# A change to a kernel

A Trainium2 kernel in raw Bass. Each change is traced through the code before it is run; then its result is given, and at the end why.

## The inputs

The reference program's inputs, by name, type and shape:

~~~text
L0_attn_x: float32 [8, 256, 128]
L0_attn_Wq: float32 [128, 128]
L0_attn_Wk: float32 [128, 128]
L0_attn_Wv: float32 [128, 128]
L0_attn_Wo: float32 [128, 128]
L0_attn_lq1: float32 [8]
L0_attn_lk1: float32 [8]
L0_attn_lq2: float32 [8]
L0_attn_lk2: float32 [8]
L0_ffn_Wr: float32 [128, 8]
L0_ffn_br: float32 [8]
L0_ffn_W1: float32 [8, 128, 512]
L0_ffn_b1: float32 [8, 512]
L0_ffn_g1: float32 [8, 512]
L0_ffn_be1: float32 [8, 512]
L0_ffn_W2: float32 [8, 512, 128]
L0_ffn_b2: float32 [8, 128]
L0_ffn_g2: float32 [8, 128]
L0_ffn_be2: float32 [8, 128]
~~~

## The kernel

This version passes the check below. Parts that the changes do not touch are left out, as marked.

~~~python
from contextlib import ExitStack
import math
import concourse.bass as bass
from concourse import mybir
F32 = mybir.dt.float32
BF16 = mybir.dt.bfloat16
I32 = mybir.dt.int32
U32 = mybir.dt.uint32
ALU = mybir.AluOpType
ACT = mybir.ActivationFunctionType
X = mybir.AxisListType.X
P = 128
BATCH, SEQ, DIM = 8, 256, 128
TOK = BATCH * SEQ
TT = TOK // P
NE, TOPK, FF = 8, 2, 512
FC = FF // P
SLOT_TILES = TOPK * TOK // P + NE - 1
EPS = 1e-5
BIG = 3.0e38
HEADS, HD, SUB = 8, 8, 16
VD = DIM // HEADS
# ... lines 23 to 29 stand in the diff
    def __call__(self, ins):
        ins.then_inc(self.sem, 1)
        self.n += 1
        self.eng.wait_ge(self.sem, self.n)
class LoopSteps:
    def __init__(self, eng, sem):
        self.eng, self.sem, self.base, self.n = eng, sem, 0, 0
    def start(self, base):
        self.base, self.n = base, 0
    def __call__(self, ins):
        ins.then_inc(self.sem, 1)
        self.n += 1
        self.eng.wait_ge(self.sem, self.base + self.n)
def build(nc, x, Wq, Wk, Wv, Wo, lq1, lk1, lq2, lk2, Wr, br, W1, b1, g1, be1, W2, b2, g2, be2, out, stages=("f1", "at", "f2")):
    with ExitStack() as ctx:
        def sb(name, shape, dt=F32):
            return ctx.enter_context(nc.sbuf_tensor(name, shape, dt))
        def sem(name):
            return ctx.enter_context(nc.semaphore(name))
        bank = [ctx.enter_context(nc.psum_tensor(f"bank{i}", [P, 512], F32)) for i in range(3)]
        quad = ctx.enter_context(nc.psum_tensor("quad", [P, 4, 512], F32))
        bank += [quad[:, i, :] for i in range(4)]
        bank.append(ctx.enter_context(nc.psum_tensor("bank7", [P, 512], F32)))
        xn_dram = nc.dram_tensor("xn_scratch", [TOK, DIM], F32).ap()
        y_dram = nc.dram_tensor("y_scratch", [SLOT_TILES * P, DIM], F32).ap()
        xs = sb("xs", [P, TT, DIM])
        xn = sb("xn", [P, TT, DIM])
# ... lines 57 to 70 left out
        ident = sb("ident", [P, P])
# ... lines 72 to 74 left out
        before = sb("before", [P, P], BF16)
# ... lines 76 to 93 left out
        gate = sb("gate", [P, TOPK, TT])
# ... lines 95 to 99 left out
        tri = sb("tri", [P, NE, NE])
        rank = sb("rank", [P, TT, NE])
        posf = sb("posf", [P, TOPK * TT])
        posi = sb("posi", [P, TOPK * TT], I32)
# ... lines 104 to 110 stand in the diff
        slot_t = sb("slot_t", [P, 40])
        slot_u = sb("slot_u", [P, 40], U32)
        ecmp = sb("ecmp", [1, 40, NE])
        eidf = sb("eidf", [1, 40])
# ... lines 115 to 124 left out
        st2 = sb("st2", [P, 2, 6])
        mv2 = sb("mv2", [P, 2, 2])
        sd2 = sb("sd2", [P, 2, 1])
# ... lines 128 to 134 stand in the diff
        s_ld_w1 = sem("s_ld_w1")
        s_bc = sem("s_bc")
        s_ld_a = sem("s_ld_a")
# ... lines 138 to 151 left out
        ident16 = sb("ident16", [P, P], BF16)
        mask_q = sb("mask_q", [P, P], BF16)
        mask_k = sb("mask_k", [P, P], BF16)
        neg_half = sb("neg_half", [P, 32])
        wrow = sb("wrow", [P, 4, DIM])
        wqkvo = sb("wqkvo", [P, 4, DIM])
# ... lines 158 to 161 left out
        neg_lam = sb("neg_lam", [P, 1])
        ast = sb("ast", [P, 2, 6])
        amv = sb("amv", [P, 2, 2])
        ave = sb("ave", [P, 2])
        ars = sb("ars", [P, 2])
        axn = sb("axn", [P, 2, DIM])
        axT = sb("axT", [P, 2 * P])
        qk = sb("qk", [P, 2, 2, DIM])
        part = sb("part", [P, 3, 2, 2 * DIM], BF16)
        q6 = sb("q6", [P, 2 * SUB, SLOTS, HD], BF16)
        k6 = sb("k6", [P, 2 * SUB, SLOTS, HD], BF16)
        vaug = sb("vaug", [P, 2, HEADS, VD + 1])
        kT = sb("kT", [P, HEADS, 2 * P], BF16)
        qT = sb("qT", [P, HEADS, 2 * P], BF16)
        qmT = sb("qmT", [P, HEADS, 2 * P], BF16)
        mx = sb("mx", [P, 2 * SUB])
        mpart = sb("mpart", [P, 3, 2 * SUB], BF16)
        prob = sb("prob", [P, 2, 2, 3 * P])
        rsum = sb("rsum", [P, 2, SUB])
        ow = sb("ow", [P, 2, SUB, VD])
        od = sb("od", [P, 2, HEADS, VD])
# ... lines 183 to 195 stand in the diff
        def moe_sync(sp, S, last):
            sp.wait_ge(S["xn"], TT)
            sp.dma_start(xn_dram.rearrange("(t p) d -> p t d", p=P), xn[:]).then_inc(S["xnst"], 16)
            def store(n, i, u):
                sp.wait_ge(S["yf"], n + 1)
                sp.dma_start(y_dram[bass.ds(n * P, P), :], yo[:, u, :]).then_inc(S[f"yst{u}"], 16)
            with sp.Fori(0, (SLOT_TILES - 1) // 2) as i:
# ... lines 203 to 210 left out
        def moe_gpsimd(pool, S):
            pool.wait_ge(S["xnst"], 16)
            pool.wait_ge(S["slot"], 1)
            def gather(n, i, u):
                pool.indirect_dma_start(out=xg[:, u, :], out_offset=None, in_=xn_dram,
                                        in_offset=bass.IndirectOffsetOnAxis(ap=slot_u[:, n:n + 1] if isinstance(n, int) else slot_u[:, bass.ds(n, 1)], axis=0)
                                        ).then_inc(S[f"xg{u}"], 16)
            def finish(n, i, u):
                e = pool.value_load(eid[0:1, bass.ds(n, 1)], min_val=0, max_val=NE - 1)
                pool.wait_ge(S["yn"], n + 1)
                if not (isinstance(n, int) and n < 2):
                    pool.wait_ge(S[f"yst{u}"], i * 16)
                pool.tensor_tensor(yo[:, u, :], yn[:, u, :], g2b[:, bass.ds(e * DIM, DIM)], ALU.mult).then_inc(S["lpool"], 1)
                pool.wait_ge(S["lpool"], n + 1)
                pool.tensor_tensor(yo[:, u, :], yo[:, u, :], be2b[:, bass.ds(e * DIM, DIM)], ALU.add).then_inc(S["yf"], 1)
            pool.wait_ge(S["eid"], 1)
            for n in range(4):
                gather(n, 0, n)
            for n in range(SLOT_TILES):
                if n + 4 < SLOT_TILES:
                    pool.wait_ge(S["xTp"], n + 1)
                    gather(n + 4, 0, n % 4)
# ... lines 233 to 248 stand in the diff
            for g in range(4):
                act.wait_ge(S["xnTp"], g + 1)
                if g:
                    act.wait_ge(S["lgp"], g)
                act.copy(xnT[:], bank[g % 2][:].rearrange("p (a b) -> p a b", a=4)).then_inc(S["xnTc"], 1)
            act.wait_ge(S["top"], 1)
            act.activation(gden[:], mw[:], ACT.Exp).then_inc(S["gexp"], 1)
            def copy_xT(m, u):
                act.wait_ge(S["xTp"], m + 1)
                if not (isinstance(m, int) and m < 2):
                    act.wait_ge(S["h"], m - 1)
                act.copy(xT[:, u, :], bank[0][:, 0:P]).then_inc(S["xTc"], 1)
            def relu(m, u):
                act.wait_ge(S["h"], m + 1)
                if not (isinstance(m, int) and m < 2):
                    act.wait_ge(S["hTp"], m - 1)
                    act.wait_ge(S["bn"], m - 1)
                act.activation(hh[:, u, :], bank[1 + u][:], ACT.Relu).then_inc(S["relu"], 1)
# ... lines 267 to 272 left out
            def body(n, u, do_x=True, do_h=True, lag=True):
                act.wait_ge(S["hTp"], n + 1)
                if not (isinstance(n, int) and n < 2):
                    act.wait_ge(S["A"], n - 1)
# ... lines 277 to 286 stand in the diff
            relu(0, 0)
            sqrt1(0, 0)
            body(0, 0, lag=False)
            body(1, 1)
            with act.Fori(1, (SLOT_TILES - 3) // 2) as i:
                for u in range(2):
                    body(i * 2 + u, u)
            for n in range(SLOT_TILES - 3, SLOT_TILES):
                body(n, n % 2, do_x=n + 2 < SLOT_TILES, do_h=n + 1 < SLOT_TILES)
            sqrt2(SLOT_TILES - 1, (SLOT_TILES - 1) % 2)
        def moe_tensor(pe, S, first):
            pe.wait_ge(s_const, NCONST)
            for g in range(4):
# ... lines 300 to 302 left out
                for j in range(4):
                    last = pe.transpose(bank[g % 2][:, j * P:(j + 1) * P], xn[:, 4 * g + j, :], ident[:])
                last.then_inc(S["xnTp"], 1)
                pe.wait_ge(S["xnTc"], g + 1)
                for j in range(4):
                    t = 4 * g + j
                    last = pe.matmul(bank[2][:, t * NE:(t + 1) * NE], xnT[:, j, :], wrs[:], start=True, stop=True)
# ... lines 310 to 318 left out
            for t in range(TT):
                last = pe.matmul(bank[4][:, 0:NE], ones16[:], picked[:, t, :], start=(t == 0), stop=(t == TT - 1))
            last.then_inc(S["rankp"], 1)
            for c in range(TOPK * TT):
                if c % 8 == 0:
                    pe.wait_ge(S["oh"], c // 8 + 1)
                last = pe.matmul(bank[5][:, 0:80], oh_lo[:, c, :], oh_hi[:, c, :, :], start=(c == 0), stop=(c == TOPK * TT - 1))
# ... lines 326 to 380 left out
        def moe_vector(dve, S, step, first):
# ... lines 382 to 397 left out
            for k in range(TOPK):
                src = lg if k == 0 else lg2
# ... lines 400 to 407 left out
            dve.tensor_tensor(mw[:], m12[:, 1, :], m12[:, 0, :], ALU.subtract).then_inc(S["top"], 1)
# ... lines 409 to 412 left out
            step(dve.tensor_tensor(tri[:], e_lt[:], ntile[:, None, :].to_broadcast([P, NE, NE]), ALU.mult))
            step(dve.tensor_reduce(start[:], tri[:], X, ALU.add))
            step(dve.tensor_tensor(end[:], start[:], ntile[:], ALU.add))
            step(dve.scalar_tensor_tensor(rank[:], start[:, None, :].to_broadcast([P, TT, NE]), float(P),
                                          bank[3][:, 0:TT * NE].rearrange("p (a b) -> p a b", b=NE), ALU.mult, ALU.add))
            for k in range(TOPK):
# ... lines 419 to 425 stand in the diff
            for q in range(4):
                c = slice(8 * q, 8 * q + 8)
                step(dve.tensor_tensor(oh_lo[:, c, :], lo_f[:, c, None].to_broadcast([P, 8, P]),
                                       lo_iota[:, None, :].to_broadcast([P, 8, P]), ALU.is_equal))
                step(dve.tensor_tensor(oh_hi[:, c, 1, :], hi_f[:, c, None].to_broadcast([P, 8, 40]),
                                       tile_iota[:, None, :].to_broadcast([P, 8, 40]), ALU.is_equal))
                step(dve.tensor_tensor(oh_hi[:, c, 0, :], oh_hi[:, c, 1, :],
                                       tcol[:, c, None].to_broadcast([P, 8, 40]), ALU.mult))
                dve.tensor_scalar(oh_hi[:, c, 1, :], oh_hi[:, c, 1, :], row_id[:], None, ALU.mult).then_inc(S["oh"], 1)
# ... lines 435 to 444 left out
            dve.tensor_tensor(gate[:, 1, :], gate[:, 0, :], gden[:], ALU.mult).then_inc(S["gate"], 1)
            if first:
                weights_vector(dve, step)
            ls = LoopSteps(dve, S["lstep"])
            PER = 4
# ... lines 450 to 497 left out
            with dve.Fori(2, (SLOT_TILES - 1) // 2) as i:
                for u in range(2):
                    body(i * 2 + u, u)
# ... lines 501 to 646 stand in the diff
            dve.wait_ge(A["lame"], 1)
# ... lines 648 to 718 stand in the diff
            step(dve.tensor_tensor(b1lo[:], b1s[:], b1hi[:, 0, :], ALU.subtract))
            step(dve.tensor_copy(b1hi[:, 1, :], b1lo[:]))
            step(dve.tensor_tensor(b1lo[:], b1lo[:], b1hi[:, 1, :], ALU.subtract))
# ... lines 722 to 728 left out
            for h in range(2):
                dve.wait_ge(s_mean, h + 1)
                for a in range(4):
                    e = 4 * h + a
                    ins = dve.tensor_tensor(w2cv[:, e], w2cv[:, e],
# ... lines 734 to 737 left out
        def weights_tensor(pe):
            pe.wait_ge(s_colc, 1)
            pe.wait_ge(s_ld_w2, 16)
            for h in range(2):
                for a in range(4):
# ... lines 743 to 747 left out
                    last = pe.matmul(o, ones[0:1, :], b2row[:, e * DIM:(e + 1) * DIM], start=False, stop=True)
            last.then_inc(s_b2m, 1)
            w2cv = w2c[:].rearrange("p (a c d) -> p a c d", a=NE, c=FC)
            for h in range(2):
                pe.wait_ge(s_w2g, h + 1)
                for c in range(FC):
                    last = pe.matmul(bank[1 + h][:].rearrange("p (a d) -> p a d", d=DIM), mean_w[:],
# ... lines 755 to 757 left out
        hold = sb("hold", [1, 2])
        gpad = sb("gpad", [1, 2])
# ... lines 760 to 779 left out
        def _(pool):
            st = Steps(pool, s_pool)
# ... lines 782 to 793 left out
            pool.iota(first_w[:], pattern=[[-1, NE]], base=NE, **io).then_inc(s_const, 1)
            pool.iota(lo_iota[:], pattern=[[1, P]], base=0, **io).then_inc(s_const, 1)
            pool.iota(tile_iota[:], pattern=[[1, 40]], base=0, **io).then_inc(s_const, 1)
            pool.iota(tcol[:], pattern=[[0, TOPK], [1, TT]], base=0, **io).then_inc(s_const, 1)
            pool.iota(row_id[:], pattern=[[0, 1]], base=0, channel_multiplier=1, allow_small_or_imprecise_dtypes=True).then_inc(s_const, 1)
            pool.wait_ge(s_const, 10)
            st(pool.tensor_copy(ident16[:], ident[:]))
            st(pool.memset(mask_q[:], 0.0))
            pool.affine_select(out=mask_k[:], in_=mask_q[:], compare_op=ALU.is_ge, fill=-BIG, base=0,
                               pattern=[[1, P]], channel_multiplier=-1).then_inc(s_const, 1)
# ... lines 804 to 809 stand in the diff
            pool.memset(k6[:, :, MAXSLOT, 0:3], 1.0).then_inc(s_const, 1)
            pool.memset(vaug[:, :, :, VD:VD + 1], 1.0).then_inc(s_const, 1)
            pool.wait_ge(s_const, 15)
            pool.dma_start(brb[:], br.rearrange("(o a) -> o a", o=1).to_broadcast([P, NE])).then_inc(s_bc, 16)
            pool.dma_start(g2b[:], g2.rearrange("(o a) d -> o (a d)", o=1).to_broadcast([P, NE * DIM])).then_inc(s_bc, 16)
            pool.dma_start(be2b[:], be2.rearrange("(o a) d -> o (a d)", o=1).to_broadcast([P, NE * DIM])).then_inc(s_bc, 16)
# ... lines 816 to 819 left out
            for h in range(2):
                pool.tensor_tensor(w2c[:].rearrange("p (a d) -> p a d", d=DIM)[:, 16 * h:16 * h + 16, :],
                                  w2s[:, 4 * h:4 * h + 4].rearrange("p a c d -> p (a c) d"),
                                  cols[:, 16 * h:16 * h + 16, None].to_broadcast([P, 16, DIM]), ALU.mult).then_inc(s_w2g, 1)
            for j, w in enumerate((lq1, lk1, lq2, lk2)):
# ... lines 825 to 832 stand in the diff
            for k in stages:
                att_scalar(act) if k == "at" else moe_scalar(act, sems[k])
        @block.tensor
        def _(pe):
            pe.wait_ge(s_ld_w, 16 * 6)
            pe.wait_ge(s_const, NCONST)
            pe.transpose(bank[6][:, 0:96], rows[:], ident[0:96, 0:96]).then_inc(s_cols, 1)
            for n, k in enumerate(stages):
                att_tensor(pe) if k == "at" else moe_tensor(pe, sems[k], n == 0)
        @block.vector
        def _(dve):
# ... lines 844 to 851 stand in the diff
STAGES = ("f1", "at", "f2")
def kernel(**inputs):
    import numpy as _np
# ... lines 855 to 867 left out
~~~

## The check

Each version is built for the chip and then run in the instruction-level simulator with its race detector on. The run must end, and the outputs must be finite and agree with the reference within bounds. A version can fail by a data race, a semaphore race, a deadlock, NaN or inf, wrong values, a read of memory that it has not written, or a refusal by the build. The simulator fills memory that was never written with NaN and refuses most reads of bytes that still belong to an earlier tile.

## Change 1, to the kernel above

~~~diff
--- before.py
+++ after.py
@@ -23,7 +23,7 @@
 SLOTS, MAXSLOT = 8, 6
 LAMBDA_INIT = 0.8 - 0.6 * math.exp(-0.3 * 6)
 GUARD = 2.0 ** 60
-ATT_STEPS = 26
+FRONT_STEPS, BACK_STEPS = 16, 7
 class Steps:
     def __init__(self, eng, sem):
         self.eng, self.sem, self.n = eng, sem, 0
@@ -104,7 +104,7 @@
         hi_i = sb("hi_i", [P, TOPK * TT], I32)
         hi_f = sb("hi_f", [P, TOPK * TT])
         lo_f = sb("lo_f", [P, TOPK * TT])
-        posu = sb("posu", [P, TOPK * TT], U32)
+        posu = sb("posu", [P, TOPK, TT + 2], U32)
         oh_lo = sb("oh_lo", [P, TOPK * TT, P], BF16)
         oh_hi = sb("oh_hi", [P, TOPK * TT, 2, 40], BF16)
         tcol = sb("tcol", [P, TOPK * TT])
@@ -128,7 +128,8 @@
         r2 = sb("r2", [P, 2, 1])
         yn = sb("yn", [P, 2, DIM])
         yo = sb("yo", [P, 2, DIM])
-        yg = sb("yg", [P, 4, TOPK, DIM])
+        yg = sb("yg", [P, 2, TOPK, DIM])
+        idx = sb("idx", [P, TOPK, 2], U32)
         s_ld_x = sem("s_ld_x")
         s_ld_w = sem("s_ld_w")
         s_ld_w2 = sem("s_ld_w2")
@@ -183,13 +184,14 @@
         osq = sb("osq", [P, 2, HEADS, VD])
         oms = sb("oms", [P, 2 * HEADS])
         orr = sb("orr", [P, 2 * HEADS])
+        vnew = sb("vnew", [P, 2, DIM])
         oT = sb("oT", [P, 2 * P])
         a_names = ("wT wTc lam lame laml var rs xn xTp xTc proj qkv clamp part kcopy qcopy kTp kTc qTp qTc s smax mparts "
-                   "qmTp qmTc st prob o on msq rms onorm oTp oTc res step").split()
+                   "qmTp qmTc st prob o on msq rms onorm oTp oTc res fstep bstep vc vaug x2").split()
         A = {n: sem(f"at_{n}") for n in a_names} if "at" in stages else {}
         names = ("x_ready mv sd rstd xn xnst xnTp xnTc lgp lg top gexp gate picked rankp pos oh slotp slot eid "
                  "xg0 xg1 xg2 xg3 xTp xTc h relu bn mv1 sq1 hTp hTa hTb A ya mv2 sq2 yn yf yst0 yst1 "
-                 "yg0 yg1 yg2 yg3 comb lstep lpool").split()
+                 "yg0 yg1 idx comb lstep lpool").split()
         sems = {k: {n: sem(f"{k}_{n}") for n in names} for k in stages if k != "at"}
         block = ctx.enter_context(nc.Block())
         NCONST = 16
@@ -233,16 +235,17 @@
                 if n:
                     finish(n - 1, (n - 1) // 2, (n - 1) % 2)
             finish(SLOT_TILES - 1, (SLOT_TILES - 1) // 2, 0)
+        def combine_gpsimd(pool, S):
             pool.wait_ge(S["yst0"], 16 * ((SLOT_TILES + 1) // 2))
             pool.wait_ge(S["yst1"], 16 * (SLOT_TILES // 2))
-            for t in range(TT):
-                if t >= 4:
-                    pool.wait_ge(S["comb"], t - 3)
-                for k in range(TOPK):
-                    c = k * TT + t
-                    pool.indirect_dma_start(out=yg[:, t % 4, k, :], out_offset=None, in_=y_dram,
-                                            in_offset=bass.IndirectOffsetOnAxis(ap=posu[:, c:c + 1], axis=0)
-                                            ).then_inc(S[f"yg{t % 4}"], 16)
+            def turn(b):
+                pool.wait_ge(S["idx"], b + 1)
+                for u in range(2):
+                    for k in range(TOPK):
+                        pool.indirect_dma_start(out=yg[:, u, k, :], out_offset=None, in_=y_dram,
+                                                in_offset=bass.IndirectOffsetOnAxis(ap=idx[:, k, u:u + 1], axis=0)
+                                                ).then_inc(S[f"yg{u}"], 16)
+            return turn
         def moe_scalar(act, S):
             act.wait_ge(S["mv"], TT)
             act.activation(sdev[:], mv[:, :, 1], ACT.Sqrt, bias=eps_c[:]).then_inc(S["sd"], 1)
@@ -277,10 +280,11 @@
                 act.copy(hT[:, u, 0:256], bank[3][:, 0:256]).then_inc(S["hTa"], 1)
                 if do_x:
                     copy_xT(n + 2, u)
+                if do_h:
+                    relu(n + 1, 1 - u)
                 if lag:
                     sqrt2(n - 1, 1 - u)
                 if do_h:
-                    relu(n + 1, 1 - u)
                     sqrt1(n + 1, 1 - u)
             copy_xT(0, 0)
             copy_xT(1, 1)
@@ -419,7 +423,7 @@
                 step(dve.tensor_tensor(eq[:], oh[:, k], rank[:], ALU.mult))
                 step(dve.tensor_reduce(posf[:, k * TT:(k + 1) * TT], eq[:], X, ALU.add))
             step(dve.tensor_copy(posi[:], posf[:]))
-            dve.tensor_copy(posu[:], posf[:]).then_inc(S["pos"], 1)
+            dve.tensor_copy(posu[:, :, 0:TT], posf[:].rearrange("p (k t) -> p k t", k=TOPK)).then_inc(S["pos"], 1)
             step(dve.tensor_scalar(hi_i[:], posi[:], 7, None, ALU.arith_shift_right))
             step(dve.tensor_copy(hi_f[:], hi_i[:]))
             step(dve.scalar_tensor_tensor(lo_f[:], hi_f[:], -float(P), posf[:], ALU.mult, ALU.add))
@@ -501,146 +505,181 @@
             body(SLOT_TILES - 1, 0, do_h=False)
             y_part(SLOT_TILES - 1, 0)
             y_norm(SLOT_TILES - 1, 0)
-            base = TT + PER * SLOT_TILES
-            for t in range(TT):
-                dve.wait_ge(S[f"yg{t % 4}"], 32 * (t // 4 + 1))
-                dve.scalar_tensor_tensor(xs[:, t, :], yg[:, t % 4, 0, :], gate[:, 0, t:t + 1], xs[:, t, :],
-                                         ALU.mult, ALU.add).then_inc(S["lstep"], 1)
-                dve.wait_ge(S["lstep"], base + t + 1)
-                dve.scalar_tensor_tensor(xs[:, t, :], yg[:, t % 4, 1, :], gate[:, 1, t:t + 1], xs[:, t, :],
-                                         ALU.mult, ALU.add).then_inc(S["comb"], 1)
-        def att_gpsimd(pool):
-            with pool.Fori(0, BATCH) as b:
-                pool.wait_ge(A["var"], b + 1)
-                pool.tensor_tensor(ars[:], ave[:], neg_half[:, 0:2], ALU.pow).then_inc(A["rs"], 1)
-                pool.wait_ge(A["part"], b + 1)
-                pool.tensor_tensor(gpad[:, 1:2], neg_half[0:1, 0:1], neg_half[0:1, 0:1], ALU.mult)
-                for j, at in ((0, slice(0, 4, 3)), (0, slice(5, 6)), (1, slice(1, 5, 3)), (2, slice(2, 3))):
-                    n = len(range(*at.indices(8)))
-                    last = pool.tensor_copy(k6[:, :, at, :], part[:, j, 1, :].rearrange("p (a e) -> p a e", e=HD)[:, :, None, :]
-                                            .to_broadcast([P, 2 * SUB, n, HD]))
-                last.then_inc(A["kcopy"], 1)
-                pool.wait_ge(A["msq"], b + 1)
-                pool.tensor_tensor(orr[:], oms[:], neg_half[:, 0:2 * HEADS], ALU.pow).then_inc(A["rms"], 1)
+        def combine_vector(dve, S, base):
+            def next_index(b):
+                dve.tensor_copy(idx[:], posu[:, :, bass.ds(b * 2, 2)]).then_inc(S["idx"], 1)
+            def turn(b):
+                for k in range(TOPK):
+                    for u in range(2):
+                        if k == 0:
+                            dve.wait_ge(S[f"yg{u}"], b * 32 + 32)
+                        else:
+                            dve.wait_ge(S["lstep"], b * 2 + (base + u + 1))
+                        ins = dve.scalar_tensor_tensor(
+                            xs[:, bass.ds(b * 2 + u, 1), :].rearrange("p a e -> p (a e)"), yg[:, u, k, :],
+                            gate[:, k:k + 1, bass.ds(b * 2 + u, 1)].rearrange("p a e -> p (a e)"),
+                            xs[:, bass.ds(b * 2 + u, 1), :].rearrange("p a e -> p (a e)"), ALU.mult, ALU.add)
+                        ins.then_inc(S["lstep" if k == 0 else "comb"], 1)
+            return next_index, turn
+        def turns(eng, turn):
+            turn(0, True, False)
+            with eng.Fori(1, BATCH) as t:
+                turn(t, True, True)
+            turn(BATCH, False, True)
+        def att_gpsimd(pool, gather):
+            def turn(t, front, back):
+                if front:
+                    pool.wait_ge(A["var"], t + 1)
+                    pool.tensor_tensor(ars[:], ave[:], neg_half[:, 0:2], ALU.pow).then_inc(A["rs"], 1)
+                    gather(t + 1)
+                if back:
+                    pool.wait_ge(A["msq"], t)
+                    pool.tensor_tensor(orr[:], oms[:], neg_half[:, 0:2 * HEADS], ALU.pow).then_inc(A["rms"], 1)
+            gather(0)
+            turns(pool, turn)
         def att_scalar(act):
             act.wait_ge(A["wT"], 1)
             act.copy(wqkvo[:].rearrange("p a b -> p (a b)"), bank[7][:]).then_inc(A["wTc"], 1)
             act.wait_ge(A["lam"], 1)
             act.activation(lam_e[:], lam_s[:], ACT.Exp).then_inc(A["lame"], 1)
-            with act.Fori(0, BATCH) as b:
-                act.wait_ge(A["xTp"], b + 1)
-                act.copy(axT[:], bank[0][:, 0:2 * P]).then_inc(A["xTc"], 1)
-                for u in range(2):
-                    act.wait_ge(A["proj"], b * 2 + u + 1)
-                    act.activation(qk[:, 0, u, :], bank[1][:, 0:DIM], ACT.Copy, scale=HD ** -0.5)
-                    act.copy(qk[:, 1, u, :], bank[1][:, DIM:2 * DIM])
-                    act.copy(vaug[:, u, :, 0:VD], bank[1][:, 2 * DIM:3 * DIM].rearrange("p (a e) -> p a e", e=VD)).then_inc(A["qkv"], 1)
-                for u in range(2):
-                    act.wait_ge(A["kTp"], b * 2 + u + 1)
-                    act.copy(kT[:, :, u * P:u * P + P], bank[2][:].bitcast(BF16).rearrange("p (a e) -> p a e", e=P)).then_inc(A["kTc"], 1)
-                for u in range(2):
-                    act.wait_ge(A["qmTp"], b * 2 + u + 1)
-                    act.copy(qmT[:, :, u * P:u * P + P], bank[2][:].bitcast(BF16).rearrange("p (a e) -> p a e", e=P)).then_inc(A["qmTc"], 1)
+            def turn(t, front, back):
+                c = t - 1
+                if back:
+                    for u, bk in enumerate((2, 0)):
+                        act.wait_ge(A["qmTp"], c * 2 + u + 1)
+                        act.copy(qmT[:, :, u * P:u * P + P], bank[bk][:].bitcast(BF16).rearrange("p (a e) -> p a e", e=P)).then_inc(A["qmTc"], 1)
                 for g in range(HEADS):
-                    act.wait_ge(A["st"], b * 8 + g + 1)
-                    if g >= 2:
-                        act.wait_ge(A["o"], b * 8 + g - 1)
-                    act.activation(prob[:, g % 2], quad[:, g % 2 * 2:g % 2 * 2 + 2, 0:3 * P], ACT.Exp).then_inc(A["prob"], 1)
-                act.wait_ge(A["oTp"], b + 1)
-                act.copy(oT[:], bank[1][:, 0:2 * P]).then_inc(A["oTc"], 1)
+                    if back:
+                        act.wait_ge(A["st"], c * 8 + g + 1)
+                        if g >= 2:
+                            act.wait_ge(A["o"], c * 8 + g - 1)
+                        act.activation(prob[:, g % 2], quad[:, g % 2 * 2:g % 2 * 2 + 2, 0:3 * P], ACT.Exp).then_inc(A["prob"], 1)
+                    if front and g == 1:
+                        act.wait_ge(A["xTp"], t + 1)
+                        act.copy(axT[:], bank[1][:, 0:2 * P]).then_inc(A["xTc"], 1)
+                    if front and g in (3, 4):
+                        u = g - 3
+                        act.wait_ge(A["proj"], t * 2 + u + 1)
+                        act.activation(qk[:, 0, u, :], bank[1][:, 0:DIM], ACT.Copy, scale=HD ** -0.5)
+                        act.copy(qk[:, 1, u, :], bank[1][:, DIM:2 * DIM]).then_inc(A["qkv"], 1)
+                        if u == 0:
+                            act.copy(vnew[:, 0, :], bank[1][:, 2 * DIM:3 * DIM]).then_inc(A["vc"], 1)
+                        else:
+                            act.copy(vnew[:, 1, :], bank[1][:, 2 * DIM:3 * DIM]).then_inc(A["vc"], 1)
+                if front:
+                    for u in range(2):
+                        act.wait_ge(A["kTp"], t * 2 + u + 1)
+                        act.copy(kT[:, :, u * P:u * P + P], quad[:, u, :].bitcast(BF16).rearrange("p (a e) -> p a e", e=P)).then_inc(A["kTc"], 1)
+                    for u in range(2):
+                        act.wait_ge(A["qTp"], t * 2 + u + 1)
+                        act.copy(qT[:, :, u * P:u * P + P], quad[:, 2 + u, :].bitcast(BF16).rearrange("p (a e) -> p a e", e=P)).then_inc(A["qTc"], 1)
+                if back:
+                    act.wait_ge(A["oTp"], c + 1)
+                    act.copy(oT[:], bank[1][:, 0:2 * P]).then_inc(A["oTc"], 1)
+            turns(act, turn)
         def att_tensor(pe):
             pe.wait_ge(s_ld_a, 80)
             for j in range(4):
                 last = pe.transpose(bank[7][:, j * P:(j + 1) * P], wrow[:, j, :], ident[:])
             last.then_inc(A["wT"], 1)
-            def turn8(src, u):
+            pe.wait_ge(A["wTc"], 1)
+            def turn8(src, u, dst):
                 for hp in range(HEADS):
-                    last = pe.transpose(bank[2 + 0 if src is not q6 else 2][:].bitcast(BF16)[:, hp * P:hp * P + P],
+                    last = pe.transpose(dst.bitcast(BF16)[:, hp * P:hp * P + P],
                                         src[:, u * SUB + 2 * hp:u * SUB + 2 * hp + 2].rearrange("p a s e -> p (a s e)"), ident16[:])
                 return last
-            with pe.Fori(0, BATCH) as b:
-                pe.wait_ge(A["xn"], b + 1)
-                for u in range(2):
-                    last = pe.transpose(bank[0][:, u * P:u * P + P], axn[:, u, :], ident[:])
-                last.then_inc(A["xTp"], 1)
-                pe.wait_ge(A["xTc"], b + 1)
-                for u in range(2):
+            def scores(b, n):
+                u, h0, per = (0, 8 * n, 4) if n < 2 else (1, 4 * (n - 2), 2)
+                w = (u + 1) * P
+                if n >= 2:
+                    pe.wait_ge(A["smax"], b * 6 + n - 1)
+                for a in range(per):
+                    hs = [(h, slice(64 * (h % 2), 64 * (h % 2) + MAXSLOT * HD), quad[:, n % 2 * 2 + h % 2, a * w:(a + 1) * w])
+                          for h in (h0 + 2 * a, h0 + 2 * a + 1)]
                     if u:
-                        pe.wait_ge(A["qkv"], b * 2 + 1)
-                    pe.matmul(bank[1][:, 0:3 * DIM], axT[:, u * P:u * P + P], wqkvo[:, 0:3, :], start=True, stop=True).then_inc(A["proj"], 1)
-                pe.wait_ge(A["kcopy"], b + 1)
-                for u in range(2):
-                    if u:
-                        pe.wait_ge(A["kTc"], b * 2 + 1)
-                    turn8(k6, u).then_inc(A["kTp"], 1)
-                pe.wait_ge(A["kTc"], b * 2 + 2)
-                pe.wait_ge(A["qcopy"], b + 1)
-                for u in range(2):
-                    if u:
-                        pe.wait_ge(A["qTc"], b * 2 + 1)
-                    turn8(q6, u).then_inc(A["qTp"], 1)
-                pe.wait_ge(A["qTc"], b * 2 + 2)
-                for n in range(6):
-                    u, h0, per = (0, 8 * n, 4) if n < 2 else (1, 4 * (n - 2), 2)
-                    w = (u + 1) * P
-                    if n >= 2:
-                        pe.wait_ge(A["smax"], b * 6 + n - 1)
-                    for a in range(per):
-                        hs = [(h, slice(64 * (h % 2), 64 * (h % 2) + MAXSLOT * HD), quad[:, n % 2 * 2 + h % 2, a * w:(a + 1) * w])
-                              for h in (h0 + 2 * a, h0 + 2 * a + 1)]
-                        if u:
-                            for h, r, o in hs:
-                                pe.matmul(o[:, 0:P], qT[r, h // 2, P:2 * P], kT[r, h // 2, 0:P], start=True, stop=True)
                         for h, r, o in hs:
-                            pe.matmul(o[:, w - P:w], ident16[:], mask_q[:], start=True, stop=False)
-                        for h, r, o in hs:
-                            last = pe.matmul(o[:, w - P:w], qT[r, h // 2, u * P:u * P + P], kT[r, h // 2, u * P:u * P + P],
-                                             start=False, stop=True)
-                    last.then_inc(A["s"], 1)
-                pe.wait_ge(A["mparts"], b + 1)
-                for u in range(2):
-                    if u:
-                        pe.wait_ge(A["qmTc"], b * 2 + 1)
-                    turn8(q6, u).then_inc(A["qmTp"], 1)
-                pe.wait_ge(A["qmTc"], b * 2 + 2)
-                def scores_t(g):
-                    if g >= 2:
-                        pe.wait_ge(A["prob"], b * 8 + g - 1)
-                    hs = [(slice(64 * p, 64 * p + 64), quad[:, g % 2 * 2 + p, :]) for p in range(2)]
-                    for r, o in hs:
-                        pe.matmul(o[:, P:2 * P], kT[r, g, 0:P], qmT[r, g, P:2 * P], start=True, stop=True)
-                    for r, o in hs:
-                        pe.matmul(o.rearrange("p (a e) -> p a e", e=2 * P)[:, :, 0:P], ident16[:],
-                                  mask_k[:, None, :].to_broadcast([P, 2, P]), start=True, stop=False)
-                    for r, o in hs:
-                        pe.matmul(o[:, 0:P], kT[r, g, 0:P], qmT[r, g, 0:P], start=False, stop=False)
-                    for r, o in hs:
-                        last = pe.matmul(o[:, 2 * P:3 * P], kT[r, g, P:2 * P], qmT[r, g, P:2 * P], start=False, stop=True)
-                    last.then_inc(A["st"], 1)
-                def values(g):
-                    pe.wait_ge(A["prob"], b * 8 + g + 1)
-                    v0, v1 = (vaug[:, u, g, :] for u in range(2))
-                    for p in range(2):
-                        c = slice((2 * g + p) * (VD + 1), (2 * g + p + 1) * (VD + 1))
-                        pr = prob[:, g % 2, p, :]
-                        pe.matmul(bank[7][:, c], pr[:, 0:P], v0, start=True, stop=True)
-                        pe.matmul(bank[0][:, c], pr[:, P:2 * P], v0, start=True, stop=False)
-                        last = pe.matmul(bank[0][:, c], pr[:, 2 * P:3 * P], v1, start=False, stop=True)
-                    last.then_inc(A["o"], 1)
+                            pe.matmul(o[:, 0:P], qT[r, h // 2, P:2 * P], kT[r, h // 2, 0:P], start=True, stop=True)
+                    for h, r, o in hs:
+                        pe.matmul(o[:, w - P:w], ident16[:], mask_q[:], start=True, stop=False)
+                    for h, r, o in hs:
+                        last = pe.matmul(o[:, w - P:w], qT[r, h // 2, u * P:u * P + P], kT[r, h // 2, u * P:u * P + P],
+                                         start=False, stop=True)
+                last.then_inc(A["s"], 1)
+            def scores_t(b, g):
+                if g >= 2:
+                    pe.wait_ge(A["prob"], b * 8 + g - 1)
+                hs = [(slice(64 * p, 64 * p + 64), quad[:, g % 2 * 2 + p, :]) for p in range(2)]
+                for r, o in hs:
+                    pe.matmul(o[:, P:2 * P], kT[r, g, 0:P], qmT[r, g, P:2 * P], start=True, stop=True)
+                for r, o in hs:
+                    pe.matmul(o.rearrange("p (a e) -> p a e", e=2 * P)[:, :, 0:P], ident16[:],
+                              mask_k[:, None, :].to_broadcast([P, 2, P]), start=True, stop=False)
+                for r, o in hs:
+                    pe.matmul(o[:, 0:P], kT[r, g, 0:P], qmT[r, g, 0:P], start=False, stop=False)
+                for r, o in hs:
+                    last = pe.matmul(o[:, 2 * P:3 * P], kT[r, g, P:2 * P], qmT[r, g, P:2 * P], start=False, stop=True)
+                last.then_inc(A["st"], 1)
+            def values(b, g):
+                pe.wait_ge(A["prob"], b * 8 + g + 1)
+                v0, v1 = (vaug[:, u, g, :] for u in range(2))
+                for p in range(2):
+                    c = slice((2 * g + p) * (VD + 1), (2 * g + p + 1) * (VD + 1))
+                    pr = prob[:, g % 2, p, :]
+                    pe.matmul(bank[7][:, c], pr[:, 0:P], v0, start=True, stop=True)
+                    pe.matmul(bank[0][:, c], pr[:, P:2 * P], v0, start=True, stop=False)
+                    last = pe.matmul(bank[0][:, c], pr[:, 2 * P:3 * P], v1, start=False, stop=True)
+                last.then_inc(A["o"], 1)
+            def turn(t, front, back):
+                c = t - 1
+                if back:
+                    pe.wait_ge(A["mparts"], c + 1)
+                    turn8(q6, 0, bank[2][:]).then_inc(A["qmTp"], 1)
+                    turn8(q6, 1, bank[0][:]).then_inc(A["qmTp"], 1)
+                    pe.wait_ge(A["qmTc"], c * 2 + 2)
+                    pe.wait_ge(A["vaug"], c + 1)
                 for g in range(HEADS + 1):
-                    if g < HEADS:
-                        scores_t(g)
-                    if g:
-                        values(g - 1)
-                pe.wait_ge(A["onorm"], b + 1)
-                for u in range(2):
-                    last = pe.transpose(bank[1][:, u * P:u * P + P], od[:, u].rearrange("p a e -> p (a e)"), ident[:])
-                last.then_inc(A["oTp"], 1)
-                pe.wait_ge(A["oTc"], b + 1)
-                for u in range(2):
-                    last = pe.matmul(bank[1][:, (2 + u) * P:(3 + u) * P], oT[:, u * P:u * P + P], wqkvo[:, 3, :], start=True, stop=True)
-                last.then_inc(A["res"], 1)
-        def att_vector(dve, step):
+                    if back and g < HEADS:
+                        scores_t(c, g)
+                    if back and g:
+                        values(c, g - 1)
+                    if front and g == 0:
+                        pe.wait_ge(A["xn"], t + 1)
+                        for u in range(2):
+                            last = pe.transpose(bank[1][:, u * P:u * P + P], axn[:, u, :], ident[:])
+                        last.then_inc(A["xTp"], 1)
+                    if front and g in (2, 3):
+                        u = g - 2
+                        if u == 0:
+                            pe.wait_ge(A["xTc"], t + 1)
+                        else:
+                            pe.wait_ge(A["vc"], t * 2 + 1)
+                        pe.matmul(bank[1][:, 0:3 * DIM], axT[:, u * P:u * P + P], wqkvo[:, 0:3, :], start=True, stop=True).then_inc(A["proj"], 1)
+                if front:
+                    pe.wait_ge(A["kcopy"], t + 1)
+                    for u in range(2):
+                        turn8(k6, u, quad[:, u, :]).then_inc(A["kTp"], 1)
+                    for u in range(2):
+                        turn8(q6, u, quad[:, 2 + u, :]).then_inc(A["qTp"], 1)
+                    pe.wait_ge(A["qTc"], t * 2 + 2)
+                    for n in range(3):
+                        scores(t, n)
+                if back:
+                    pe.wait_ge(A["onorm"], c + 1)
+                    for u in range(2):
+                        last = pe.transpose(bank[1][:, u * P:u * P + P], od[:, u].rearrange("p a e -> p (a e)"), ident[:])
+                    last.then_inc(A["oTp"], 1)
+                if front:
+                    scores(t, 3)
+                    scores(t, 4)
+                if back:
+                    pe.wait_ge(A["oTc"], c + 1)
+                    for u in range(2):
+                        last = pe.matmul(bank[1][:, (2 + u) * P:(3 + u) * P], oT[:, u * P:u * P + P], wqkvo[:, 3, :], start=True, stop=True)
+                    last.then_inc(A["res"], 1)
+                if front:
+                    scores(t, 5)
+            turns(pe, turn)
+        def att_vector(dve, step, next_index, combine):
             dve.wait_ge(s_ld_a, 80)
             step(dve.tensor_tensor(lam_p[:], lam_in[:, 0:4:2, :], lam_in[:, 1:4:2, :], ALU.mult))
             dve.tensor_reduce(lam_s[:], lam_p[:], X, ALU.add).then_inc(A["lam"], 1)
@@ -648,71 +687,111 @@
             step(dve.tensor_tensor(neg_lam[:], lam_e[:, 1:2], lam_e[:, 0:1], ALU.subtract))
             step(dve.tensor_scalar(neg_lam[:], neg_lam[:], -LAMBDA_INIT, None, ALU.add))
             dve.wait_ge(A["wTc"], 1)
-            ls = LoopSteps(dve, A["step"])
-            with dve.Fori(0, BATCH) as b:
-                ls.start(b * ATT_STEPS)
+            fs, bs = LoopSteps(dve, A["fstep"]), LoopSteps(dve, A["bstep"])
+            def norm(b):
                 for u in range(2):
-                    ls(dve.bn_stats(ast[:, u, :], xs[:, bass.ds(b * 2 + u, 1), :]))
-                    dve.memset(hold[:, u:u + 1], 0.0)
-                    dve.bn_aggr(amv[:, u, :], ast[:, u, :]).then_inc(A["step"], 1)
-                    ls.n += 1
-                dve.wait_ge(A["step"], ls.base + ls.n)
+                    dve.bn_stats(ast[:, u, :], xs[:, bass.ds(b * 2 + u, 1), :]).then_inc(A["fstep"], 1)
+                    fs.n += 1
+                dve.wait_ge(A["fstep"], fs.base + fs.n)
+                dve.memset(hold[:, 0:1], 0.0)
+                for u in range(2):
+                    dve.bn_aggr(amv[:, u, :], ast[:, u, :]).then_inc(A["fstep"], 1)
+                    fs.n += 1
+                dve.wait_ge(A["fstep"], fs.base + fs.n)
                 dve.tensor_scalar(ave[:], amv[:, :, 1], EPS, None, ALU.add).then_inc(A["var"], 1)
                 dve.wait_ge(A["rs"], b + 1)
                 for u in range(2):
                     last = dve.tensor_scalar(axn[:, u, :], xs[:, bass.ds(b * 2 + u, 1), :].rearrange("p a e -> p (a e)"),
                                              amv[:, u, 0:1], ars[:, u:u + 1], ALU.subtract, ALU.mult)
                 last.then_inc(A["xn"], 1)
+            def split(b, back):
                 dve.wait_ge(A["qkv"], b * 2 + 2)
                 qk2 = qk[:].rearrange("p a u e -> p a (u e)")
-                ls(dve.tensor_scalar(qk2, qk2, GUARD, -GUARD, ALU.min, ALU.max))
-                ls(dve.tensor_copy(part[:, 0], qk2))
-                ls(dve.tensor_tensor(qk2, qk2, part[:, 0], ALU.subtract))
-                ls(dve.tensor_copy(part[:, 1], qk2))
-                ls(dve.tensor_tensor(qk2, qk2, part[:, 1], ALU.subtract))
-                dve.tensor_copy(part[:, 2], qk2).then_inc(A["part"], 1)
-                dve.wait_ge(A["part"], b + 1)
-                for j, lo, n in ((0, 0, 3), (1, 3, 2), (2, 5, 1)):
-                    last = dve.tensor_copy(q6[:, :, lo:lo + n, :], part[:, j, 0, :].rearrange("p (a e) -> p a e", e=HD)[:, :, None, :]
+                fs(dve.tensor_scalar(qk2, qk2, GUARD, -GUARD, ALU.min, ALU.max))
+                for j in range(3):
+                    fs(dve.tensor_copy(part[:, j], qk2))
+                    if j < 2:
+                        fs(dve.tensor_tensor(qk2, qk2, part[:, j], ALU.subtract))
+                for dst, a, j, at in ((k6, 1, 0, slice(0, 4, 3)), (k6, 1, 0, slice(5, 6)), (k6, 1, 1, slice(1, 5, 3)), (k6, 1, 2, slice(2, 3)),
+                                      (q6, 0, 0, slice(0, 3)), (q6, 0, 1, slice(3, 5)), (q6, 0, 2, slice(5, 6))):
+                    n = len(range(*at.indices(SLOTS)))
+                    last = dve.tensor_copy(dst[:, :, at, :], part[:, j, a, :].rearrange("p (a e) -> p a e", e=HD)[:, :, None, :]
                                            .to_broadcast([P, 2 * SUB, n, HD]))
-                last.then_inc(A["qcopy"], 1)
+                last.then_inc(A["kcopy"], 1)
+            def row_max(b, n):
+                u, h0, per = (0, 8 * n, 4) if n < 2 else (1, 4 * (n - 2), 2)
+                dve.wait_ge(A["s"], b * 6 + n + 1)
+                c = u * SUB + h0
+                dve.tensor_reduce(mx[:, c:c + 2 * per].rearrange("p (a q) -> p q a", q=2),
+                                  quad[:, n % 2 * 2:n % 2 * 2 + 2, :].rearrange("p q (a e) -> p q a e", a=per), X, ALU.max
+                                  ).then_inc(A["smax"], 1)
+            def max_parts(b):
+                dve.wait_ge(A["smax"], b * 6 + 6)
+                fs(dve.tensor_scalar(mx[:], mx[:], -1.0, None, ALU.mult))
+                for j in range(3):
+                    fs(dve.tensor_copy(mpart[:, j, :], mx[:]))
+                    if j < 2:
+                        fs(dve.tensor_tensor(mx[:], mx[:], mpart[:, j, :], ALU.subtract))
+                dve.tensor_copy(q6[:, :, MAXSLOT, 0:3], mpart[:].rearrange("p j a -> p a j")).then_inc(A["mparts"], 1)
+            def outputs(c):
+                dve.wait_ge(A["o"], c * 8 + 8)
+                obs = [bank[7 if u == 0 else 0][:, 0:SUB * (VD + 1)].rearrange("p (a e) -> p a e", e=VD + 1) for u in range(2)]
                 for u in range(2):
-                    dve.wait_ge(A["qTp"], b * 2 + u + 1)
-                    dve.tensor_copy(qT[:, :, u * P:u * P + P], bank[2][:].bitcast(BF16).rearrange("p (a e) -> p a e", e=P)).then_inc(A["qTc"], 1)
-                for n in range(6):
-                    u, h0, per = (0, 8 * n, 4) if n < 2 else (1, 4 * (n - 2), 2)
-                    dve.wait_ge(A["s"], b * 6 + n + 1)
-                    c = u * SUB + h0
-                    dve.tensor_reduce(mx[:, c:c + 2 * per].rearrange("p (a q) -> p q a", q=2),
-                                      quad[:, n % 2 * 2:n % 2 * 2 + 2, :].rearrange("p q (a e) -> p q a e", a=per), X, ALU.max
-                                      ).then_inc(A["smax"], 1)
-                dve.wait_ge(A["smax"], b * 6 + 6)
-                ls(dve.tensor_scalar(mx[:], mx[:], -1.0, None, ALU.mult))
-                for j in range(3):
-                    ls(dve.tensor_copy(mpart[:, j, :], mx[:]))
-                    if j < 2:
-                        ls(dve.tensor_tensor(mx[:], mx[:], mpart[:, j, :], ALU.subtract))
-                dve.tensor_copy(q6[:, :, MAXSLOT, 0:3], mpart[:].rearrange("p j a -> p a j")).then_inc(A["mparts"], 1)
-                dve.wait_ge(A["o"], b * 8 + 8)
+                    last = dve.reciprocal(rsum[:, u, :], obs[u][:, :, VD])
+                bs(last)
+                bs(dve.tensor_scalar(rsum[:, :, 1:SUB:2], rsum[:, :, 1:SUB:2], neg_lam[:], None, ALU.mult))
                 for u in range(2):
-                    ob = bank[7 if u == 0 else 0][:, 0:SUB * (VD + 1)].rearrange("p (a e) -> p a e", e=VD + 1)
-                    ls(dve.reciprocal(rsum[:, u, :], ob[:, :, VD]))
-                    ls(dve.tensor_scalar(rsum[:, u, 1:SUB:2], rsum[:, u, 1:SUB:2], neg_lam[:], None, ALU.mult))
-                    ls(dve.tensor_tensor(ow[:, u], ob[:, :, 0:VD], rsum[:, u, :, None].to_broadcast([P, SUB, VD]), ALU.mult))
+                    last = dve.tensor_tensor(ow[:, u], obs[u][:, :, 0:VD], rsum[:, u, :, None].to_broadcast([P, SUB, VD]), ALU.mult)
+                bs(last)
                 owv = ow[:].rearrange("p u a e -> p (u a) e")
-                odv = od[:].rearrange("p u a e -> p (u a) e")
-                ls(dve.tensor_tensor(odv, owv[:, 0:2 * SUB:2, :], owv[:, 1:2 * SUB:2, :], ALU.add))
-                osv = osq[:].rearrange("p u a e -> p (u a) e")
-                ls(dve.tensor_tensor(osv, odv, odv, ALU.mult))
-                ls(dve.tensor_reduce(oms[:], osv, X, ALU.add))
+                bs(dve.tensor_tensor(odv, owv[:, 0:2 * SUB:2, :], owv[:, 1:2 * SUB:2, :], ALU.add))
+                bs(dve.tensor_tensor(osv, odv, odv, ALU.mult))
+                bs(dve.tensor_reduce(oms[:], osv, X, ALU.add))
                 dve.tensor_scalar(oms[:], oms[:], 1.0 / VD, EPS, ALU.mult, ALU.add).then_inc(A["msq"], 1)
-                dve.wait_ge(A["rms"], b + 1)
-                ls(dve.tensor_scalar(orr[:], orr[:], 1.0 - LAMBDA_INIT, None, ALU.mult))
+            odv = od[:].rearrange("p u a e -> p (u a) e")
+            osv = osq[:].rearrange("p u a e -> p (u a) e")
+            def rms(c):
+                dve.wait_ge(A["rms"], c + 1)
+                bs(dve.tensor_scalar(orr[:], orr[:], 1.0 - LAMBDA_INIT, None, ALU.mult))
                 dve.tensor_tensor(odv, odv, orr[:, :, None].to_broadcast([P, 2 * HEADS, VD]), ALU.mult).then_inc(A["onorm"], 1)
-                dve.wait_ge(A["res"], b + 1)
-                ls(dve.tensor_tensor(xs[:, bass.ds(b * 2, 2), :], xs[:, bass.ds(b * 2, 2), :],
-                                     bank[1][:, 2 * P:4 * P].rearrange("p (a e) -> p a e", e=DIM), ALU.add))
-                assert ls.n == ATT_STEPS, ls.n
+            def residual(c):
+                dve.wait_ge(A["res"], c + 1)
+                x2 = xs[:, bass.ds(c * 2, 2), :]
+                dve.tensor_tensor(x2, x2, bank[1][:, 2 * P:4 * P].rearrange("p (a e) -> p a e", e=DIM), ALU.add).then_inc(A["x2"], 1)
+            def turn(t, front, back):
+                c = t - 1
+                fs.start(t * FRONT_STEPS)
+                bs.start(c * BACK_STEPS)
+                if front:
+                    combine(t)
+                    next_index(t + 1)
+                    norm(t)
+                    split(t, back)
+                if back:
+                    outputs(c)
+                    dve.wait_ge(A["vc"], t * 2 + 2) if front else None
+                if front:
+                    dve.tensor_copy(vaug[:, :, :, 0:VD], vnew[:].rearrange("p u (a e) -> p u a e", e=VD)).then_inc(A["vaug"], 1)
+                    row_max(t, 0)
+                    row_max(t, 1)
+                if back:
+                    rms(c)
+                if front:
+                    row_max(t, 2)
+                    row_max(t, 3)
+                    row_max(t, 4)
+                if back:
+                    residual(c)
+                if front:
+                    row_max(t, 5)
+                    max_parts(t)
+                    assert fs.n == FRONT_STEPS, fs.n
+                if back:
+                    assert bs.n == BACK_STEPS, bs.n
+            next_index(0)
+            turns(dve, turn)
+            for u in range(2):
+                dve.wait_ge(sems["f1"][f"yg{u}"], 32 * (BATCH + 1))
         def weights_vector(dve, step):
             dve.wait_ge(s_ld_w, 16 * 6)
             step(dve.tensor_copy(b1hi[:, 0, :], b1s[:]))
@@ -804,6 +883,7 @@
             pool.wait_ge(s_const, 11)
             pool.affine_select(out=mask_q[:], in_=mask_q[:], compare_op=ALU.is_ge, fill=-BIG, base=0,
                                pattern=[[-1, P]], channel_multiplier=1).then_inc(s_const, 1)
+            st(pool.memset(posu[:], 0))
             pool.memset(neg_half[:], -0.5).then_inc(s_const, 1)
             st(pool.memset(q6[:].bitcast(F32), 0.0))
             st(pool.memset(k6[:].bitcast(F32), 0.0))
@@ -825,8 +905,12 @@
                 pool.dma_start(lam_in[:, j, :], w.rearrange("(o a) -> o a", o=1).to_broadcast([P, HD])).then_inc(s_lam, 16)
             pool.wait_ge(s_lam, 64)
             pool.memset(gpad[:, 0:1], 0.0).then_inc(s_ld_a, 16)
-            for k in stages:
-                att_gpsimd(pool) if k == "at" else moe_gpsimd(pool, sems[k])
+            moe_gpsimd(pool, sems["f1"])
+            att_gpsimd(pool, combine_gpsimd(pool, sems["f1"]))
+            moe_gpsimd(pool, sems["f2"])
+            gather = combine_gpsimd(pool, sems["f2"])
+            for b in range(BATCH):
+                gather(b)
         @block.scalar
         def _(act):
             act.wait_ge(s_const, NCONST)
@@ -844,8 +928,14 @@
             step = Steps(dve, s_dve)
             dve.wait_ge(s_cols, 1)
             dve.tensor_copy(cols[:], bank[6][:, 0:96]).then_inc(s_colc, 1)
-            for n, k in enumerate(stages):
-                att_vector(dve, step) if k == "at" else moe_vector(dve, sems[k], step, n == 0)
+            base = TT + 4 * SLOT_TILES
+            moe_vector(dve, sems["f1"], step, True)
+            att_vector(dve, step, *combine_vector(dve, sems["f1"], base))
+            moe_vector(dve, sems["f2"], step, False)
+            next_index, combine = combine_vector(dve, sems["f2"], base)
+            for b in range(BATCH):
+                next_index(b)
+                combine(b)
 _INS = ['L0_attn_x', 'L0_attn_Wq', 'L0_attn_Wk', 'L0_attn_Wv', 'L0_attn_Wo', 'L0_attn_lq1', 'L0_attn_lk1',
         'L0_attn_lq2', 'L0_attn_lk2', 'L0_ffn_Wr', 'L0_ffn_br', 'L0_ffn_W1', 'L0_ffn_b1', 'L0_ffn_g1',
         'L0_ffn_be1', 'L0_ffn_W2', 'L0_ffn_b2', 'L0_ffn_g2', 'L0_ffn_be2']
~~~

### Trace

1. Hunks in order.
 - `ATT_STEPS` becomes `FRONT_STEPS, BACK_STEPS = 16, 7`.
 - `posu` becomes [P, 2, 18]; `yg` halves; `idx` [P, 2, 2] and `vnew` are new.
 - Semaphores: `fstep bstep vc vaug x2 idx` are added; `step`, `yg2` and `yg3` go.
 - The combine gather becomes a per-batch `turn(b)`.
 - `relu` moves ahead of `sqrt2`.
 - `posu` is written through a 3-D view.
 - Combine on DVE becomes `next_index` and `turn`.
 - Attention is pipelined over two batches on four engines.
 - A Pool memset of `posu` is added, and the stage calls are spelled out.

2. Step counts. Front: `norm` adds 2 + 2, `split` 1 + 3 + 2, `max_parts` 1 + 3 + 2, so 16. Back: `outputs` adds `rsum`, its scaling, `ow`, `od`, `osq`, `oms` (6), and `rms` adds 1, so 7. Turn t starts at `t * FRONT_STEPS`, the back at `c * BACK_STEPS`. Both asserts hold.

3. Index padding. `gather(t + 1)` at t = 7 uses `idx` from `posu[:, :, 16:18]`. Are those bytes written? `st(pool.memset(posu[:], 0))` writes them, so row 0 is gathered. The final `wait_ge(sems["f1"][f"yg{u}"], 32 * (BATCH + 1))` = 288 matches nine turns of two 16-increments per u.

4. `yg` and `idx` reuse. Gather t+1 waits `idx` at t+2, incremented by `next_index(t + 1)`, which DVE issues after `combine(t)`. `combine(t)` waits `yg0` and `yg1` at 32t + 32, so the old index reads are finished when `idx` is rewritten. VectorE is strict FIFO, so its reads of `yg` precede that increment. At most one turn's gathers are in flight, so the shared count is unambiguous.

5. `lstep`. `base` = 16 + 4·39 = 172, the former `TT + PER * SLOT_TILES`. Turn 0, k = 0 raises it to 173 and 174; k = 1 waits 173, then 174. At t = 7 the values are 187 and 188. The first product into `xs` is therefore guarded before the second accumulates.

6. After combine, DVE runs `next_index(t + 1)` and then `norm(t)`. In turn 0:
 - `xs[:,0]` k=1, increments `comb` to 1;
 - wait `lstep` ≥ 174, met by a k=0 instruction;
 - `xs[:,1]` k=1, increments `comb` to 2;
 - `tensor_copy(idx[:], ...)`, increments `idx`;
 - `bn_stats(ast[:, 0, :], xs[:, bass.ds(b * 2 + u, 1), :])`, reading `xs[:,0]`, then the same for `xs[:,1]`.
 Question: which wait shows that the k=1 writes have landed before `bn_stats` reads them? The `lstep` wait is met by increments that precede these writes. `next_index` has no wait. The first wait in `norm`, `dve.wait_ge(A["fstep"], fs.base + fs.n)`, follows both `bn_stats`. Nothing on DVE waits on `comb`.

7. Does queue order close it? The Trainium skill's VectorE page says that a DRAIN does not make a same-engine read-after-write safe and that a semaphore is the remedy. It also says that one intervening DVE op removed the stale read in measurement. The `idx` copy intervenes here, which helps on silicon but is not a semaphore order. The code guards the k=0 to k=1 dependence with `lstep` and every `fs`/`bs` chain with a wait. The removed loop had no such neighbour: its last combine was followed by `step(dve.tensor_tensor(lam_p...))`, whose wait came before any `bn_stats`. The new adjacency repeats in turns 0 to 7, at t = 4 on tiles 8 and 9 and at t = 7 on tiles 14 and 15. It stays open as an unordered write and read of `xs`.

8. `residual`. It increments `x2`, which no printed line waits on. Its tiles 2c and 2c+1 differ from those `norm(t)` reads. After turn 8 only the already met `yg` waits precede f2's `moe_vector`. The opening of that function is left out, so whether a step wait precedes its read of tile 14 is not settled here.

9. Bank 1. At turn t, `xTp` transposes wait `xn` = t+1, which DVE increments after `residual(c-1)` read columns 256 to 511. Projection 0 waits `xTc`; projection 1 waits `vc` = 2t+1, after ScalarE's last read. `oTp` waits `onorm`, which in turns 1 to 7 DVE reaches only after `vc` = 2t+2. `res` follows `oTc`. Each reader is covered.

10. Banks 0, 7 and `quad`. `qmT` for u=1 uses bank 0; PE waits `qmTc` = 2c+2 before `values` writes it, and DVE reads banks 0 and 7 only at `o` = 8c+8. Their next PE writer sits behind `mparts`. `kTp` into `quad[:, 0:2]` comes after `values(c, 7)` waited `prob` = 8c+8. `scores` start after `qTc` = 2t+2 and then follow `smax`. No overlap appears.

11. `q6`, `k6`, `vaug`, `vnew`. `split(t)` waits `qkv` = 2t+2, which follows both projections and so PE's `qmT` transposes of batch c. The `vaug` copy comes after `o` = 8c+8. PE waits `vaug` = c+1 before projections let ScalarE overwrite `vnew`. These close.

12. Deadlock. In turn t, DVE passes `norm` on Pool's `rs`; Pool's `gather(t + 1)` finds `idx` already t+2. PE g=2 needs `xTc`, issued by ScalarE at g=1. ScalarE g=3 needs `st` from PE g=3. PE's projection 1 needs `vc`, which ScalarE issues after that exponent. `onorm` needs row maxima 0 and 1 only; `res` comes before `scores(t, 5)`, which waits `smax` for n=3. The chain advances. For the moved `relu`, the counterpart PE and DVE lines are left out.

13. Weighing. The pipelined banks and counts hold. The dependence in step 6 has no semaphore on any schedule and is met in turn 0, ahead of the doubtful end of step 8. A race detector that asks for a wait between dependent DVE instructions is expected to report `xs` written by the k=1 combine and read by `bn_stats`. The remaining doubt is whether queue order alone satisfies it. Forecast: a data race on `xs`.

Verdict before the run: it fails with a data race (chance of passing: 36 in 100).

### Result

The version failed with a data race.

~~~text
RaceCondition: Single-core race (core 0)
READ(xs) without proper synchronization with prior op WRITE(xs) which is DVE instruction #595, but this READ is only synchronized with DVE instructions through #594.
Prior Instruction I-5940 : DVE TensorScalarPtr wait:S[f1_lstep]>=173 out=[dt.float32@xs_set:[[2048, 128], [1, 128]]] in=[dt.float32@yg_set+128:[[512, 128], [1, 128]], dt.float32@gate_set+16:[[32, 128], [1, 1]], dt.float32@xs_set:[[2048, 128], [1, 128]]] op0=AluOpType.mult reverse0=False op1=AluOpType.add reverse1=False apply_transpose=False is_tensor_scalar_addr=False is_scalar_tensor_tensor=True is_tensor_tensor_scan=False negate_second_output=False  update:S[f1_comb]++1
Current Instruction I-5944 : DVE BNStats out=[dt.float32@ast_set:[[12, 128], [1, 6]]] in=[dt.float32@xs_set:[[2048, 128], [1, 128]]]  update:S[at_fstep]++1
~~~

## Trying a fix

Step 6 found it: #595 (I-5940) is turn 0's `k == 1` write of `xs` tile 0, I-5944 the first `bn_stats`; `f1_lstep` covers only through #594. `norm` needs a wait on `comb`. Turn 0's `vc` wait and a final `x2` wait are missing likewise.

~~~diff
--- before.py
+++ after.py
@@ -766,10 +766,11 @@
                     combine(t)
                     next_index(t + 1)
+                    dve.wait_ge(sems["f1"]["comb"], t * 2 + 2)
                     norm(t)
                     split(t, back)
                 if back:
                     outputs(c)
-                    dve.wait_ge(A["vc"], t * 2 + 2) if front else None
                 if front:
+                    dve.wait_ge(A["vc"], t * 2 + 2)
                     dve.tensor_copy(vaug[:, :, :, 0:VD], vnew[:].rearrange("p u (a e) -> p u a e", e=VD)).then_inc(A["vaug"], 1)
                     row_max(t, 0)
@@ -793,4 +794,5 @@
             for u in range(2):
                 dve.wait_ge(sems["f1"][f"yg{u}"], 32 * (BATCH + 1))
+            dve.wait_ge(A["x2"], BATCH)
         def weights_vector(dve, step):
             dve.wait_ge(s_ld_w, 16 * 6)
~~~

Turn t leaves `comb` at 2t + 2, so the wait counts both `k == 1` writes. In turn 0 the `qkv` wait precedes ScalarE's copy to `vnew[:, 1, :]`; waiting `vc` = 2 in every front turn closes that hidden race. `x2` reaches 8 before f2. All three counts come from work already issued or not dependent on the waiter, so no deadlock is expected. Untested later stages and left-out lines keep some risk. Chance of passing: 83 in 100.

The patched version passed the check.

The patched version passed, not run on a chip. It cures the named race: DVE waits for both `k == 1` writes before `norm`; the `idx` copy still goes ahead of the wait. The `vc` hunk orders a cross-engine read by the code, but no run tested it or the `x2` hunk alone. That hunk waits for `vc` = 2t + 2, which is 2 in turn 0 only, not for 2 in every front turn; only turn 0 gains a wait by it. That a final `x2` wait was "missing" is a guess at `moe_vector`'s left-out opening.

## Why change 1 failed

The rule, from the message and the Trainium skill's VectorE page: on VectorE, with no explicit drain between, a same-engine read-after-write needs a completion wait that is met by the last write's own increment or by one ordered after that write. Before the change, the wait of `step` on `lam_p` stood after the last combine and ahead of any `bn_stats`. On a chip harm is unlikely: two DVE operations stand between the named pair, and the page measured that one removed the stale read, which is no guarantee for this pair.

The trace in hindsight. The forecast of a data race on `xs` was right, and step 6 decided it. Step 7 rightly noted the intervening `idx` copy, though not that the u=1 product also stands between the named pair.

Step 8 says "already met `yg` waits", which the printed code does not bear out: the last earlier DVE waits reach 32·7 + 32 = 256, and 288 is first waited for after turn 8, for the ninth gather.

Step 11 is false in "These close" for turn 0. There `back` is False, so `dve.wait_ge(A["vc"], t * 2 + 2) if front else None` is skipped. `split` waits only for `qkv` = 2, and ScalarE increments that ahead of its copy to `vnew[:, 1, :]`. Nothing then orders that copy before the `vaug` copy reads it. The failing run stopped earlier; the patched version moves the wait under `if front:`.

Step 8's other doubt, the `xs` read by f2, rests on left-out lines. The failing run does not settle it, and the patched version adds `dve.wait_ge(A["x2"], BATCH)`. Step 12 left the moved `relu` open for the same reason.

To carry over. When a fused loop places a reader behind a write of the same bytes on the same VectorE queue, check that between them stands an explicit drain or some wait that is met by the last write's own increment or by one ordered after that write, not by an earlier instruction's. Check the first turn separately: a wait under a condition that is False there guards nothing.
